# A change to a kernel

A Trainium2 kernel in raw Bass. Each change is traced through the code before it is run; then its result is given, and at the end why.

## The inputs

From the reference program:

~~~python
kernel_name = 'mk_vit_tower_cls_d2_tok_img512_r4_736758'
~~~

The reference program's inputs, by name, type and shape:

~~~text
x: float32 [64, 3, 176, 208]
cls_tok: float32 [1, 1, 128]
L0_tok_W: float32 [128, 768]
L0_tok_b: float32 [128]
L0_tok_cls_token: float32 [1, 1, 128]
L0_tok_pos_emb: float32 [1, 144, 1]
L0_attn_W_phi: float32 [8, 128, 16]
L0_attn_b_phi: float32 [8, 16]
L0_attn_W_e: float32 [8, 16, 16]
L0_attn_b_e: float32 [8, 16]
L0_attn_W_g: float32 [8, 16, 128]
L0_attn_g_bias: float32 [1, 128]
L0_attn_W_psi: float32 [8, 128, 16]
L0_attn_b_psi: float32 [8, 16]
L0_attn_W_h: float32 [8, 16, 128]
L0_attn_h_bias: float32 [1, 128]
L0_ffn_W: float32 [64, 128]
L0_ffn_B_param: float32 [64, 128]
L0_ffn_attn_cos: float32 [64, 128]
L0_ffn_attn_sin: float32 [64, 128]
L0_ffn_proj_cos_w: float32 [128, 64]
L0_ffn_proj_sin_w: float32 [128, 64]
L1_attn_Wq: float32 [128, 64]
L1_attn_bq: float32 [64]
L1_attn_Wk: float32 [128, 64]
L1_attn_bk: float32 [64]
L1_attn_Wv: float32 [128, 128]
L1_attn_bv: float32 [128]
L1_attn_gamma: float32 [128]
L1_attn_beta: float32 [128]
L1_ffn_ln1_g: float32 [128]
L1_ffn_ln1_b: float32 [128]
L1_ffn_Wq: float32 [128, 128]
L1_ffn_bq: float32 [128]
L1_ffn_Wk: float32 [128, 128]
L1_ffn_bk: float32 [128]
L1_ffn_Wv: float32 [128, 128]
L1_ffn_bv: float32 [128]
L1_ffn_Wo: float32 [128, 128]
L1_ffn_bo: float32 [128]
L1_ffn_gate_W: float32 [128, 8]
L1_ffn_gate_b: float32 [8]
L1_ffn_W1: float32 [8, 128, 512]
L1_ffn_b1: float32 [8, 512]
L1_ffn_W2: float32 [8, 512, 128]
L1_ffn_b2: float32 [8, 128]
~~~

## The kernel

This version passes the check below. Parts that the changes do not touch are left out, as marked.

~~~python
from contextlib import ExitStack
import numpy as np
import concourse.bass as bass
from concourse import mybir
ALU = mybir.AluOpType
ACT = mybir.ActivationFunctionType
F32 = mybir.dt.float32
I32 = mybir.dt.int32
I16 = mybir.dt.int16
AX = mybir.AxisListType.X
B, C, IH, IW = 64, 3, 176, 208
PS = 16
PW, PH = IH // PS, IW // PS
NPATCH = PW * PH
N = NPATCH + 2
D = 128
IMGS = 4
CHUNKS = B // IMGS
T = IMGS * N
HALF = T // 2
TT = 116
NT = T // TT
QA = 73
QB = N - QA
QS = ((0, QA), (QA, QB))
H, HD = 8, 16
E, FF = 8, 512
FC = FF // 128
DA = 64
NW = 64
NJ = 4
NI = NW // NJ
LUT = 1024
EPS = 1e-5
MASKED = -1e30
MAGIC = 12582912.0
LR_SCALE = H / (N * D)
TO_LUT = float(np.float32(LUT / (2.0 * np.pi)))
FROM_LUT = float(np.float32(2.0 * np.pi / LUT))
KB = 3
ROW = 2 * D + 2
MT = 256
TOKENS = B * N
REGION = TOKENS + MT
TILES = (TOKENS + E * (MT - 1)) // MT
TILES += -TILES % 4
NOWHERE = 16384
MINUS_PI = -3.1415925
TICKS = 2 * NI
EMB_PE = tuple(f"emb{m}" for m in range(IMGS))
EMB_DVE = ("cls", "emb01", "emb23")
FRONT_PE = ("h0", "x1T", "zg0", "zg1", "cross", "pT", "qT", "attn", "x2T")
FRONT_ACT = ("h0", "x1Ta", "x1Tb", "pT", "qT0", "qT1", "qT2", "qT3", "x2Ta", "x2Tb")
FRONT_DVE = ("bn1", "ln1", "x1", "zg0a", "zg0b", "zg1a", "zg1b", "masked", "wnew", "bnew", "h1", "bn2", "ln2", "x2")
FRONT_POOL = ("eps1", "rstd1", "hb", "eps2", "rstd2", "h1hold")
TRIG_DVE = tuple(f"{s}{g}" for g in range(NI) for s in ("k", "add", "and"))
TRIG_ACT = (*(f"{s}{g}" for g in range(NI) for s in ("cos", "sin")), "csT", "silu")
TRIG_PE = (*(f"{s}{g}" for g in range(NI) for s in ("mmcos", "mmsin")), "proj")
TRIG_POOL = ("h2",)
NORM_DVE = ("bn3", "ln3", "x3")
NORM_POOL = ("eps3", "rstd3", "hb3")
def softmax_steps(name):
    steps = []
    for i in range(IMGS):
        steps += [f"{name}0_{i}", f"{name}1_{i}"] + ([f"pv_{i - 1}"] if i else []) + [f"{name}2_{i}", f"{name}3_{i}"]
    return (*steps, f"pv_{IMGS - 1}")
BACK_PE = ("x3T", "q3", "k3", "s3", "v3a", "v3b", "pTa", "oT", "o3", "x4T", "q4", "k4", "v4",
           *(f"{s}_{r}" for r in range(2 * IMGS) for s in ("s4a", "s4b", "mT")), *softmax_steps("st"), "o4", "onT", "wo")
BACK_ACT = ("x3Ta", "x3Tb", "q3", "k3", "v3a", "v3b", "e3", "pTa", "pTb", "oT", "x4Ta", "x4Tb",
            "q4a", "q4b", "k4a", "k4b", "v4a", "v4b", *softmax_steps("exp"), "onTa", "onTb")
BACK_DVE = ("mask3a", "mask3b", "max3", "sub3", "sum3", "rec3", "p3", "y3",
            "bny", "lny", "zy", "h3", "bn4", "ln4", "x4",
            *(f"s4{h}_{r}" for r in range(2 * IMGS) for h in "ab"), "qm0", "qm1", "rsum", "on")
BACK_POOL = ("epsy", "rstdy", "eps4", "rstd4", "x4b", "kM")
ROUTE_PE = ("tT", "gate", "rank")
ROUTE_ACT = ("tTa", "tTb", "gexp")
ROUTE_DVE = ("y4", "bn5", "ln5", "z5", "t5", "glog", "gmax", "gsub",
             "gsum", "gemax", "grec", "gmask", "gscore", "gsmax", "goh", "gw",
             "slots", "slot", "pos", "index", "token", "next", "run")
ROUTE_POOL = ("eps5", "rstd5")
def value(steps, name, chunk):
    return chunk * len(steps) + steps.index(name) + 1
def need(engine, sem, steps, name, chunk):
    v = value(steps, name, chunk)
    if not isinstance(v, int) or v > 0:
        engine.wait_ge(sem, v)
def vit_tower(nc, x, cls_tok, tok_W, tok_b, tok_cls, tok_pos, W_phi, b_phi, W_e, b_e, W_g, g_bias, W_psi, b_psi,
              W_h, h_bias, ffn_W, ffn_B, ffn_cos, ffn_sin, pcos, psin, Wq3, bq3, Wk3, bk3, Wv3, bv3, gamma3, beta3,
              ln_g, ln_b, Wq4, bq4, Wk4, bk4, Wv4, bv4, Wo4, bo4, gate_W, gate_b, W1, b1, W2, b2, out, expert_rows,
              b1_cols):
    with ExitStack() as ctx:
        def sb(name, shape, dt=F32):
            return ctx.enter_context(nc.sbuf_tensor(name, shape, dt))
        def sem(name):
            return ctx.enter_context(nc.semaphore(name))
# ... lines 96 to 135 left out
        gate_row = sb("gate_row", [128, E])
        b1c = sb("b1c", [128, E, FC])
        before = sb("before", [TT, 128])
        patches = sb("patches", [2 * C * PS, 2, PW, IW])
        h0T = sb("h0T", [D, IMGS, N])
        h0_tok = sb("h0_tok", [TT, NT, D])
        hb_tok = h0_tok
        x1_room = sb("x1_room", [128, NT * D])
        x1_tok = x1_room[0:TT].rearrange("p (t d) -> p t d", t=NT)
        x1T = h0T[:, :, :].rearrange("d i n -> d (i n)")
        zg = sb("zg", [QA, 2, IMGS, 256])
        wnew = sb("wnew", [128, IMGS, 128])
        bnew = sb("bnew", [128, IMGS])
        pT = sb("pT", [128, T])
        tT = pT
        qT = x1T
        h1_tok = sb("h1_tok", [TT, NT, D])
        h1_hold = sb("h1_hold", [TT, NT, D])
        x2T = sb("x2T", [D, T])
        kbuf = sb("kbuf", [D, KB, 2, NJ, T], I16)
        trig_buf = sb("trig_buf", [D, 2, 2, NJ, T])
        trig = trig_buf[:, 0]
# ... lines 158 to 162 left out
        hid = sb("hid", [128, H * T])
        hidf = hid[:, :]
        q3T, k3T, oT, pTa = (hidf[0:n, T * i:T * i + T] for i, n in enumerate((128, 128, D, QA)))
        pTb = hidf[0:QB, 4 * T:4 * T + IMGS * QB]
        v3 = hidf[0:QA, 5 * T:5 * T + 2 * IMGS * D].rearrange("p (a i d) -> p a i d", a=2, i=IMGS)
        kM = hidf.rearrange("p (h k) -> p h k", h=H)
        q4T = sb("q4T", [128, 2, T])
        onT = q4T[:, 0]
        k4T = sb("k4T", [128, 2, T])
        o4T = k4T
        s3 = sb("s3", [QA, 2, IMGS, N])
        e3 = hidf[0:QA, 0:2 * IMGS * N].rearrange("p (a i k) -> p a i k", a=2, i=IMGS)
        p4 = [trig[0:QA, b].rearrange("p j k -> p (j k)").rearrange("p (t g j k) -> p t g j k", t=2, g=2, j=NJ)
              for b in range(2)]
        xT = sb("xT", [D, T])
        m3 = sb("m3", [QA, 2 * IMGS])
        sum3 = sb("sum3", [QA, 2 * IMGS])
        rec3 = sb("rec3", [QA, 2 * IMGS])
        y_tok = sb("y_tok", [TT, NT, D])
        z_tok = on_tok = y_tok
# ... lines 183 to 212 left out
        TB = 4
        tailf = [trig_buf[:, k].rearrange("p a j k -> p (a j k)") for k in range(2)]
        def tail(b, at, n):
            return tailf[b // 2][:, at + n * (b % 2):at + n * (b % 2) + n]
        tail_w = [tail(b, 0, 1024) for b in range(TB)]
        tail_rows = [tail(b, 2048, 2 * ROW).rearrange("p (a c) -> p a c", a=2) for b in range(TB)]
        tail_b2 = [tail(b, 3088, D) for b in range(TB)]
        tail_b1 = [tail(b, 3344, FC) for b in range(TB)]
        tail_tT = [tail(b, 3352, MT) for b in range(2)]
        tail_hid = [hidf[:, 1024 * b:1024 * b + 1024].rearrange("p (f k) -> p f k", f=FC) for b in range(2)]
        tail_out = [hidf[:, 2048 + MT * b:2048 + MT * b + MT].rearrange("p (a d) -> p a d", a=2) for b in range(2)]
        tail_ids = sb("tail_ids", [128, 2, 2], I32)
        pad_rows = sb("pad_rows", [128, ROW])
        pad_at = sb("pad_at", [128, 2])
        pad_slot = sb("pad_slot", [128, 2, E])
        pad_index = sb("pad_index", [128, 2, E], I32)
        region = sb("region", [1, E])
        cum = sb("cum", [1, E])
# ... lines 231 to 233 left out
        where = sb("where", [1, 4])
        where_i = sb("where_i", [1, TB, 2], I32)
        psum = ctx.enter_context(nc.psum_tensor("psum", [128, 8, 512], F32))
        acc_ps = psum[:, 0:2, :]
        fr = psum[:, 2:4, :]
        bk = psum[:, 4:8, :]
        fr_tok = fr[0:TT].rearrange("p a b -> p (a b)")[:, 0:NT * D]
        fr_flat = fr.rearrange("p a b -> p (a b)")
        bk_flat = bk.rearrange("p a b -> p (a b)")
        acc_flat = acc_ps.rearrange("p a b -> p (a b)")
        tile_hid_ps = bk[:, 0:2].rearrange("p a (f k) -> p (a f) k", f=2)
        tile_T_ps = [fr[:, b, 0:MT] for b in range(2)]
        tile_mm_ps = [bk[:, 2 + b, 0:MT] for b in range(2)]
        loaded_w = sem("weights_loaded")
        copied_w = sem("patch_weights_copied")
        su_pool = sem("setup_pool")
        su_dve = sem("setup_dve")
        su_pe = sem("setup_pe")
        su_act = sem("setup_act")
        x_loaded = [sem(f"{p}_images_loaded") for p in ("even", "odd")]
        e_pe, e_dve = sem("embed_pe"), sem("embed_dve")
        f_pe, f_act, f_dve, f_pool = sem("front_pe"), sem("front_act"), sem("front_dve"), sem("front_pool")
        t_pe, t_act, t_dve, t_pool = sem("trig_pe"), sem("trig_act"), sem("trig_dve"), sem("trig_pool")
        b_pe, b_act, b_dve, b_pool = sem("back_pe"), sem("back_act"), sem("back_dve"), sem("back_pool")
        n_dve, n_pool = sem("norm_dve"), sem("norm_pool")
        r_pe, r_act, r_dve, r_pool = sem("route_pe"), sem("route_act"), sem("route_dve"), sem("route_pool")
        routed = sem("rows_routed")
        scratch_set = sem("scratch_set")
        padded_at = sem("padding_rows_placed")
        tile_at, tile_loaded = sem("tile_placed"), [sem(f"tile_{b}_loaded") for b in range(TB)]
        tile_T, tile_tT = sem("tile_transposed"), sem("tile_transposed_out")
        tile_hid, tile_gelu, tile_mm = sem("tile_hidden"), sem("tile_gelu"), sem("tile_product")
        tile_ids, tile_done, tile_sum, place = sem("tile_tokens"), sem("tile_done"), sem("tile_sum"), sem("placing")
        stored = sem("stored")
        def row(ap, n=128):
            return ap.unsqueeze(0).to_broadcast([n, *ap.shape])
        W_all = W_g.rearrange("h e w -> (h e) w")
        loads = [
            (tokw_in, tok_W), (addend[:, 2:N], row(tok_pos[0, 1:NPATCH + 1, 0])),
            (su_col[:, 0:1], tok_b.unsqueeze(1)), (su_col[:, 1:2], cls_tok[0, 0].unsqueeze(1)),
# ... lines 274 to 308 left out
        LOADED = 16 * (len(loads) + len(padded))
        ZEROED = 6
        out_rows = out.rearrange("b n d -> (b n) d")
        dve_waited, pool_waited, sp_waited = sem("dve_waited"), sem("pool_waited"), sem("sync_waited")
        def take_waits(engine, waited):
            engine.sem_inc(waited, 1)
        def loads_of_tile(k, b):
            return 80 * (k // TB + 1) if isinstance(k, int) else 80 // TB * (k - b) + 80
        block = ctx.enter_context(nc.Block())
        @block.sync
        def _(sp):
            def load(m, c):
                if m < 2:
                    need(sp, e_pe, EMB_PE, f"emb{m + 2}", c - 1)
                else:
                    need(sp, e_pe, EMB_PE, f"emb{m - 2}", c)
                for q in range(2):
                    for ch in range(C):
                        at = C * PS * q + PS * ch
                        sp.dma_start(patches[at:at + PS, m % 2, :, 0:IW - q],
                                     x[IMGS * c + m, ch, :, q:IW].rearrange("(w r) k -> r w k", r=PS)
                                     ).then_inc(x_loaded[m % 2], 16)
            def body(i):
                for m in range(IMGS):
                    load(m, i + 2)
            load(0, 0)
            load(1, 0)
            with nc.allow_non_contiguous_dma(reason="bias columns, once"):
                for dst, src in loads:
                    sp.dma_start(dst, src).then_inc(loaded_w, 16)
            sp.wait_ge(su_dve, ZEROED)
            for dst, src in padded:
                sp.dma_start(dst, src).then_inc(loaded_w, 16)
            sp.wait_ge(su_act, 2)
            sp.dma_start(patch_w[C * PS:].rearrange("p a d -> p (a d)"), odd_w).then_inc(copied_w, 16)
            load(2, 0)
            load(3, 0)
            for m in range(IMGS):
                load(m, 1)
            with nc.allow_non_contiguous_dma(reason="16 bytes a partition, once"):
                sp.dma_start(b1_cols.rearrange("e p k -> p e k"), b1c[:, :, :]).then_inc(scratch_set, 16)
            sp.wait_ge(su_dve, SU_DVE)
            for a in range(2):
                sp.dma_start(expert_rows[E * REGION + 128 * a:E * REGION + 128 * a + 128],
# ... lines 353 to 355 left out
            with sp.Fori(2, CHUNKS - 2) as i:
                body(i)
            def load_tile(k, b, first):
                if not first:
                    sp.wait_ge(tile_mm, k - TB + 1)
                    take_waits(sp, sp_waited)
                    sp.wait_ge(tile_done, k - TB + 1)
                    take_waits(sp, sp_waited)
                sp.wait_ge(tile_at, k + 1)
                take_waits(sp, sp_waited)
                start = sp.value_load(where_i[0:1, b, 0:1], min_val=0, max_val=E * REGION)
                e = sp.value_load(where_i[0:1, b, 1:2], min_val=0, max_val=E - 1)
                loaded = tile_loaded[b]
                sp.dma_start(tail_rows[b], expert_rows[bass.ds(start, MT)].rearrange("(a p) c -> p a c", a=2)
                             ).then_inc(loaded, 16)
                sp.dma_start(tail_w[b][:, 0:FF], W1[bass.ds(e, 1)].rearrange("e d f -> d (e f)")).then_inc(loaded, 16)
                sp.dma_start(tail_w[b][:, FF:].rearrange("p (k d) -> p k d", k=FC),
                             W2[bass.ds(e, 1)].rearrange("e (k p) d -> p (e k) d", p=128)).then_inc(loaded, 16)
                sp.dma_start(tail_b1[b], b1_cols[bass.ds(e, 1)].rearrange("e p k -> p (e k)")).then_inc(loaded, 16)
                sp.dma_start(tail_b2[b], b2[bass.ds(e, 1)].to_broadcast([128, D])).then_inc(loaded, 16)
            sp.wait_ge(scratch_set, 48)
            sp.wait_ge(routed, 80 * CHUNKS + 16 * 2 * E)
            for b in range(TB):
                load_tile(b, b, True)
            with sp.Fori(1, TILES // TB) as i:
                for b in range(TB):
                    load_tile(TB * i + b, b, False)
            sp.wait_ge(stored, 32 * TILES)
        @block.gpsimd
        def _(pool):
            nc.gpsimd.memset(ident[:, :], 0.0).then_inc(su_pool, 1)
            nc.gpsimd.memset(block_mask[:, :], 1.0).then_inc(su_pool, 1)
            nc.gpsimd.memset(maskA[:, :], 0.0).then_inc(su_pool, 1)
            nc.gpsimd.memset(maskB[:, :], 0.0).then_inc(su_pool, 1)
# ... lines 390 to 399 left out
            for e in range(E):
                nc.gpsimd.memset(run[:, e:e + 1], float(REGION * e)).then_inc(su_pool, 1)
                nc.gpsimd.memset(region[:, e:e + 1], float(REGION * e)).then_inc(su_pool, 1)
            pool.wait_ge(su_pool, 6 + E + 5 + 2 * E)
            nc.gpsimd.affine_select(out=before[:, :], in_=before[:, :], compare_op=ALU.is_gt, fill=0.0, base=0,
                                    pattern=[[1, 128]], channel_multiplier=-1).then_inc(su_pool, 1)
# ... lines 406 to 408 left out
            nc.gpsimd.affine_select(out=bm, in_=bm, compare_op=ALU.is_ge, fill=0.0, base=0,
                                    pattern=[[-HD, H], [0, HD]], channel_multiplier=1).then_inc(su_pool, 1)
            pool.wait_ge(su_pool, 14 + 3 * E)
            nc.gpsimd.affine_select(out=bm, in_=bm, compare_op=ALU.is_ge, fill=0.0, base=HD - 1,
                                    pattern=[[HD, H], [0, HD]], channel_multiplier=-1).then_inc(su_pool, 1)
            nc.gpsimd.affine_select(out=maskA[:, :], in_=maskA[:, :], compare_op=ALU.is_ge, fill=MASKED, base=0,
                                    pattern=[[-1, QA]], channel_multiplier=1).then_inc(su_pool, 1)
            nc.gpsimd.affine_select(out=maskB[:, :], in_=maskB[:, :], compare_op=ALU.is_ge, fill=MASKED, base=QA,
                                    pattern=[[-1, N]], channel_multiplier=1).then_inc(su_pool, 1)
            nc.gpsimd.affine_select(out=head_mask[:, :], in_=head_mask[:, :], compare_op=ALU.is_ge, fill=0.0, base=0,
                                    pattern=[[-32, NJ]], channel_multiplier=1).then_inc(su_pool, 1)
            for g in range(2):
                nc.gpsimd.affine_select(out=head_neg[:, g], in_=head_neg[:, g], compare_op=ALU.not_equal, fill=-1.0,
                                        base=-HD - g, pattern=[[-32, NJ]], channel_multiplier=1).then_inc(su_pool, 1)
            pool.wait_ge(su_pool, 20 + 3 * E)
            nc.gpsimd.affine_select(out=head_mask[:, :], in_=head_mask[:, :], compare_op=ALU.is_ge, fill=0.0,
                                    base=HD - 1, pattern=[[32, NJ]], channel_multiplier=-1).then_inc(su_pool, 1)
            def ln(sem_in, steps_in, name, eps, c, sem_out, steps_out):
                need(pool, sem_in, steps_in, "ln" + name, c)
                take_waits(pool, pool_waited)
                nc.gpsimd.tensor_scalar(ve[name][:, :], mv[name][:, :, 1], EPS, 1.0, ALU.add,
                                        ALU.mult).then_inc(sem_out, 1)
                need(pool, sem_out, steps_out, "eps" + name, c)
                nc.gpsimd.tensor_tensor(rstd[name][:, :], ve[name][:, :], minus_half[:, :],
                                        ALU.pow).then_inc(sem_out, 1)
            def front(tick, c):
                if tick == 5:
                    ln(f_dve, FRONT_DVE, "1", EPS, c, f_pool, FRONT_POOL)
                if tick == 8:
                    need(pool, f_act, FRONT_ACT, "h0", c)
                    need(pool, f_dve, FRONT_DVE, "x1", c)
                    nc.gpsimd.tensor_tensor(hb_tok[:, :, :], h0_tok[:, :, :],
                                            hbias_row[0:TT].unsqueeze(1).to_broadcast([TT, NT, D]),
                                            ALU.add).then_inc(f_pool, 1)
                if tick == 13:
                    ln(f_dve, FRONT_DVE, "2", EPS, c, f_pool, FRONT_POOL)
            def hold(c):
                need(pool, f_dve, FRONT_DVE, "ln2", c)
                need(pool, t_pool, TRIG_POOL, "h2", c - 1)
                take_waits(pool, pool_waited)
                nc.gpsimd.tensor_copy(h1_hold[:, :, :], h1_tok[:, :, :]).then_inc(f_pool, 1)
            def trig_end(c):
                need(pool, t_act, TRIG_ACT, "silu", c)
                need(pool, f_pool, FRONT_POOL, "h1hold", c)
                nc.gpsimd.tensor_tensor(h2_tok[:, :, :], h1_hold[:, :, :], silu_tok[:, :, :],
                                        ALU.add).then_inc(t_pool, 1)
            def back(tick, c):
# ... lines 456 to 469 left out
                if tick == 18:
                    need(pool, b_act, BACK_ACT, "k4b", c)
                    take_waits(pool, pool_waited)
                    for h in range(H):
                        g, j = h // NJ, h % NJ
# ... lines 475 to 477 left out
            def route(tick, c):
                if tick == 9:
                    need(pool, r_dve, ROUTE_DVE, "run", c)
                    take_waits(pool, pool_waited)
                    for t in range(NT):
                        nc.gpsimd.indirect_dma_start(
                            out=expert_rows, out_offset=bass.IndirectOffsetOnAxis(ap=row_index[:, t:t + 1], axis=0),
                            in_=rows[:, t], in_offset=None).then_inc(routed, 16)
            pool.wait_ge(loaded_w, LOADED)
            pool.wait_ge(su_dve, SU_DVE)
            def body(i, fronts=True, trigs=True, backs=True, routes=True):
                for tick in range(TICKS):
                    if routes:
                        route(tick, i - 2)
                    if backs:
                        back(tick, i - 1)
                    if fronts:
                        front(tick, i + 1)
                if trigs:
                    trig_end(i)
                    ln(n_dve, NORM_DVE, "3", EPS, i, n_pool, NORM_POOL)
                if fronts:
                    hold(i + 1)
                if backs:
                    ln(r_dve, ROUTE_DVE, "5", EPS, i - 1, r_pool, ROUTE_POOL)
# ... lines 503 to 510 left out
            body(CHUNKS + 1, fronts=False, trigs=False, backs=False)
            pool.wait_ge(padded_at, 1)
            for a in range(2):
                for e in range(E):
# ... lines 515 to 517 left out
            def store_tile(k, b):
                pool.wait_ge(tile_done, k + 1)
                take_waits(pool, pool_waited)
                for a in range(2):
                    nc.gpsimd.indirect_dma_start(
                        out=out_rows, out_offset=bass.IndirectOffsetOnAxis(ap=tail_ids[:, b, a:a + 1], axis=0),
                        in_=tail_out[b][:, a], in_offset=None, bounds_check=TOKENS - 1,
                        oob_is_err=False).then_inc(stored, 16)
            with pool.Fori(0, TILES // 2) as i:
                for b in range(2):
                    store_tile(2 * i + b, b)
        @block.vector
        def _(dve):
            v = nc.vector
            v.memset(bd_we[:, :], 0.0).then_inc(su_dve, 1)
            v.memset(bq4c[:, :], 0.0).then_inc(su_dve, 1)
            v.memset(bk4c[:, :], 0.0).then_inc(su_dve, 1)
# ... lines 535 to 591 left out
            def stats(src, name, c, sem_d, steps):
                for t in range(NT):
                    i = v.bn_stats(bn[name][:, t], src[:, t])
                i.then_inc(sem_d, 1)
                need(dve, sem_d, steps, "bn" + name, c)
                take_waits(dve, dve_waited)
                for t in range(NT):
                    i = v.bn_aggr(mv[name][:, t], bn[name][:, t])
                i.then_inc(sem_d, 1)
            def normal(src, name, c, sem_d, steps, sem_p, steps_p, dst):
                need(dve, sem_d, steps, "ln" + name, c)
                need(dve, sem_p, steps_p, "rstd" + name, c)
                for t in range(NT):
                    i = v.tensor_scalar(dst[:, t], src[:, t], mv[name][:, t, 0:1], rstd[name][:, t:t + 1],
                                        ALU.subtract, ALU.mult)
                i.then_inc(sem_d, 1)
            def embed_out(c):
                need(dve, f_pe, FRONT_PE, "attn", c - 1)
                v.tensor_copy(h0T[:, :, 0:2], addend[:, 0:2].unsqueeze(1).to_broadcast([D, IMGS, 2])).then_inc(e_dve, 1)
                for k in range(2):
                    need(dve, e_pe, EMB_PE, f"emb{2 * k + 1}", c)
                    v.tensor_tensor(h0T[:, 2 * k:2 * k + 2, 2:N],
                                    fr[:, k, 0:2 * NPATCH].rearrange("d (p n) -> d p n", p=2),
                                    addend[:, 2:N].unsqueeze(1).to_broadcast([D, 2, NPATCH]),
                                    ALU.add).then_inc(e_dve, 1)
# ... lines 617 to 661 left out
            def trig_wrap(c, g):
                b = g % KB
                need(dve, t_dve, TRIG_DVE, f"k{g}", c)
                v.tensor_scalar(kbuf[:, b, 0], kbuf[:, b, 1], float(LUT // 4), None, ALU.add).then_inc(t_dve, 1)
                need(dve, t_dve, TRIG_DVE, f"add{g}", c)
                v.tensor_scalar(kbuf[:, b], kbuf[:, b], LUT - 1, None, ALU.bitwise_and).then_inc(t_dve, 1)
            def back(tick, c):
                s3v = s3[:, :, :, :].rearrange("p a i k -> p (a i) k")
                e3v = e3[:, :, :, :].rearrange("p a i k -> p (a i) k")
                if tick == 3:
                    need(dve, b_pe, BACK_PE, "s3", c)
                    v.tensor_tensor(s3[:, 0, :, 0:QA], bk[0:QA, 0, 0:IMGS * QA].rearrange("p (i k) -> p i k", i=IMGS),
                                    maskA[:, :].unsqueeze(1).to_broadcast([QA, IMGS, QA]), ALU.add).then_inc(b_dve, 1)
                    v.tensor_tensor(s3[0:QB, 1].rearrange("p (a i) k -> p a i k", a=2),
                                    bk[0:QB, 1:3, 0:HALF].rearrange("p a (i k) -> p a i k", i=2),
# ... lines 677 to 731 left out
            def softmax_end(c):
                need(dve, b_pe, BACK_PE, "o4", c)
                o4 = bk_flat[0:TT, 0:2 * NT * 128].rearrange("p (h k) -> p h k", k=32)
                v.reciprocal(r4[:, :], o4[:, :, HD]).then_inc(b_dve, 1)
                need(dve, b_dve, BACK_DVE, "rsum", c)
                v.tensor_tensor(on_tok[:, :, :].rearrange("p t (h k) -> p (t h) k", k=HD), o4[:, :, 0:HD],
                                r4[:, :].unsqueeze(2).to_broadcast([TT, NT * H, HD]), ALU.mult).then_inc(b_dve, 1)
            def norm_stats(c):
                need(dve, t_pool, TRIG_POOL, "h2", c)
                stats(h2_tok, "3", c, n_dve, NORM_DVE)
            def norm_out(c):
                need(dve, r_dve, ROUTE_DVE, "y4", c - 1)
                normal(h2_tok, "3", c, n_dve, NORM_DVE, n_pool, NORM_POOL, x3_tok)
            def y4_stats(c):
                need(dve, b_pe, BACK_PE, "wo", c)
                need(dve, b_pool, BACK_POOL, "x4b", c)
                v.tensor_tensor(y_tok[:, :, :].rearrange("p t d -> p (t d)"), bk_flat[0:TT, 1024:1024 + NT * D],
                                x4b_tok[:, :, :].rearrange("p t d -> p (t d)"), ALU.add).then_inc(r_dve, 1)
                need(dve, r_dve, ROUTE_DVE, "y4", c)
                stats(y_tok, "5", c, r_dve, ROUTE_DVE)
                need(dve, r_dve, ROUTE_DVE, "ln5", c)
                for t in range(NT):
                    i = v.scalar_tensor_tensor(out=z_tok[:, t], in0=y_tok[:, t], scalar=mv["5"][:, t, 0:1],
                                               in1=g5_row[0:TT], op0=ALU.subtract, op1=ALU.mult)
                i.then_inc(r_dve, 1)
            def t_out(c):
                need(dve, r_dve, ROUTE_DVE, "z5", c)
                need(dve, r_pool, ROUTE_POOL, "rstd5", c)
                for t in range(NT):
                    i = v.scalar_tensor_tensor(out=t_tok[:, t], in0=z_tok[:, t], scalar=rstd["5"][:, t:t + 1],
                                               in1=b5_row[0:TT], op0=ALU.mult, op1=ALU.add)
                i.then_inc(r_dve, 1)
            def route(tick, c):
                gmax, gsum, gemax, grec, gsmax = (gs[:, i] for i in range(5))
                def over(a):
                    return a.unsqueeze(2).to_broadcast([TT, NT, E])
# ... lines 768 to 804 left out
            def need_routed(eng, c):
                if not isinstance(c, int) or c > 0:
                    eng.wait_ge(routed, 80 * c)
            dve.wait_ge(su_dve, SU_DVE)
            def body(i, embeds=True, fronts=True, trigs=True, backs=True, routes=True):
                for tick in range(TICKS):
                    if routes:
                        route(tick, i - 2)
                    if backs:
                        back(tick, i - 1)
                    if fronts:
                        front(tick, i + 1)
                    if trigs and 2 <= tick < 2 * (NI - KB) + 2:
                        if tick % 2 == 0:
                            trig_steps(i, tick // 2 - 1 + KB)
                        else:
                            trig_wrap(i, tick // 2 - 1 + KB)
                for g in range(KB):
                    if fronts:
                        trig_steps(i + 1, g)
                        trig_wrap(i + 1, g)
                    if trigs and g == 0:
                        norm_stats(i)
                if backs:
                    softmax_end(i - 1)
                    y4_stats(i - 1)
                if trigs:
                    norm_out(i)
                if backs:
                    t_out(i - 1)
                if embeds:
                    embed_out(i + 2)
# ... lines 837 to 853 left out
            v.tensor_copy(pad_index[:, :, :], pad_slot[:, :, :]).then_inc(padded_at, 1)
            v.tensor_scalar(cum[:, :], cum[:, :], 1.0 / MT, (MT - 0.5) / MT - 0.5, ALU.mult, ALU.add).then_inc(place, 1)
            dve.wait_ge(place, 5)
            v.tensor_scalar(cum[:, :], cum[:, :], MAGIC, None, ALU.add).then_inc(place, 1)
# ... lines 858 to 862 left out
            def place_tile(k, b):
                at = 6 + E + PLACE * k
                dve.wait_ge(place, at)
                v.tensor_scalar(tile_no[:, :], tile_no[:, :], 1.0, None, ALU.add).then_inc(place, 1)
                dve.wait_ge(place, at + 1)
                v.tensor_scalar(past[:, :], cum[:, :], tile_no[:, 0:1], None, ALU.is_le).then_inc(place, 1)
                dve.wait_ge(place, at + 2)
                v.tensor_reduce(where[:, 0:1], past[:, :], AX, ALU.add).then_inc(place, 1)
                v.tensor_tensor(past_cum[:, :], past[:, :], cum[:, :], ALU.mult).then_inc(place, 1)
                dve.wait_ge(place, at + 4)
                v.tensor_reduce(where[:, 1:2], past_cum[:, :], AX, ALU.max).then_inc(place, 1)
                v.tensor_scalar(where[:, 3:4], where[:, 0:1], float(E - 1), None, ALU.min).then_inc(place, 1)
                dve.wait_ge(place, at + 6)
                v.tensor_tensor(where[:, 1:2], tile_no[:, :], where[:, 1:2], ALU.subtract).then_inc(place, 1)
                v.tensor_scalar(where[:, 2:3], where[:, 0:1], float(REGION), None, ALU.mult).then_inc(place, 1)
                dve.wait_ge(place, at + 8)
                v.scalar_tensor_tensor(out=where[:, 2:3], in0=where[:, 1:2], scalar=float(MT), in1=where[:, 2:3],
                                       op0=ALU.mult, op1=ALU.add).then_inc(place, 1)
                dve.wait_ge(place, at + 9)
                v.tensor_scalar(where_i[:, b, :], where[:, 2:4], float(E * REGION), None, ALU.min).then_inc(tile_at, 1)
                v.memset(past_cum[:, 0:1], 0.0).then_inc(place, 1)
            def tile_in(k, b, first):
                dve.wait_ge(tile_T, k + 1)
                if not first:
                    dve.wait_ge(tile_mm, k - 1)
                v.tensor_copy(tail_tT[b % 2], tile_T_ps[b % 2]).then_inc(tile_tT, 1)
                if not first:
                    dve.wait_ge(stored, 32 * (k - 1))
                v.tensor_copy(tail_ids[:, b % 2], tail_rows[b][:, :, 2 * D + 1]).then_inc(tile_ids, 1)
            def tile_end(k, b):
                dve.wait_ge(tile_mm, k + 1)
                out_b = tail_out[b % 2]
                v.tensor_tensor(out_b, tile_mm_ps[b % 2].rearrange("p (a d) -> p a d", a=2),
                                tail_b2[b].unsqueeze(1).to_broadcast([128, 2, D]), ALU.add).then_inc(tile_sum, 1)
                dve.wait_ge(tile_sum, k + 1)
                dve.wait_ge(tile_ids, k + 1)
                for a in range(2):
                    i = v.scalar_tensor_tensor(out=out_b[:, a], in0=out_b[:, a],
                                               scalar=tail_rows[b][:, a, 2 * D:2 * D + 1],
                                               in1=tail_rows[b][:, a, D:2 * D], op0=ALU.mult, op1=ALU.add)
                i.then_inc(tile_done, 1)
            def tile(k, b):
                tile_in(k, b, isinstance(k, int) and k < 2)
                if not isinstance(k, int) or k > 0:
                    tile_end(k - 1, (b - 1) % TB)
                dve.wait_ge(tile_loaded[b], loads_of_tile(k, b))
                place_tile(k + TB, b)
            for b in range(TB):
                place_tile(b, b)
            for b in range(TB):
                tile(b, b)
            with dve.Fori(1, TILES // TB) as i:
                for b in range(TB):
                    tile(TB * i + b, b)
            tile_end(TILES - 1, TB - 1)
        @block.scalar
        def _(act):
            a = nc.scalar
            act.wait_ge(su_pe, 1)
            pw = bk_flat[0:C * PS, 0:PS * D].rearrange("p (a q d) -> p a q d", q=2, d=D)
            a.activation(patch_w[0:C * PS], pw[:, :, 0], ACT.Copy).then_inc(su_act, 1)
            a.activation(odd_w.rearrange("p (a d) -> p a d", d=D), pw[:, :, 1], ACT.Copy).then_inc(su_act, 1)
            def evict_T(dst, flat, s):
                a.activation(dst[:, 0:4 * TT], flat[:, 0:4 * TT], ACT.Copy).then_inc(s, 1)
                a.activation(dst[:, 4 * TT:T], flat[:, 512:512 + TT], ACT.Copy).then_inc(s, 1)
            def halves(dst):
                return dst.rearrange("p (a k) -> p a k", a=2)
# ... lines 930 to 951 left out
            def trig_step(tick, c):
                g, cs = tick // 2, tick % 2
                s = ("mmcos", "mmsin")[cs]
                need(act, t_dve, TRIG_DVE, f"and{g}", c)
                if g >= 2:
                    need(act, t_pe, TRIG_PE, f"{s}{g - 2}", c)
                else:
                    need(act, t_pe, TRIG_PE, f"{s}{NI - 2 + g}", c - 1)
                    need(act, b_pe, BACK_PE, f"pv_{IMGS - 1}", c - 2)
                a.activation(trig_buf[:, g % 2, cs], kbuf[:, g % KB, cs], ACT.Sin, bias=MINUS_PI,
                             scale=FROM_LUT).then_inc(t_act, 1)
            def trig_end(c):
                need(act, t_pe, TRIG_PE, f"mmsin{NI - 1}", c)
                a.activation(halves(csT[:, :]), acc_ps[:, :, 0:HALF], ACT.Copy).then_inc(t_act, 1)
                need(act, t_pe, TRIG_PE, "proj", c)
                need(act, b_dve, BACK_DVE, "h3", c - 1)
                a.activation(silu_tok[:, :, :].rearrange("p t d -> p (t d)"), acc_flat[0:TT, 0:NT * D],
                             ACT.Silu).then_inc(t_act, 1)
            def back(tick, c):
# ... lines 971 to 978 left out
                if tick == 3:
                    need(act, b_pe, BACK_PE, "v3a", c)
                    a.activation(v3[:, 0].rearrange("p i d -> p (i d)"), bk[0:QA, 3, :], ACT.Copy).then_inc(b_act, 1)
                if tick == 4:
                    need(act, b_pe, BACK_PE, "v3b", c)
# ... lines 984 to 988 left out
                if tick == 9:
                    need(act, b_pe, BACK_PE, "pTa", c)
                    a.activation(halves(pTa), bk[0:QA, 0:2, 0:HALF], ACT.Copy).then_inc(b_act, 1)
                    a.activation(pTb[:, :], bk[0:QB, 2, 0:IMGS * QB], ACT.Copy).then_inc(b_act, 1)
                if tick == 10:
# ... lines 994 to 1013 left out
            def pv_out(i, c):
                need(act, b_pe, BACK_PE, f"pv_{i}", c)
                a.activation(o4T[:, :, N * i:N * i + N], acc_ps[:, i % 2, 0:2 * N].rearrange("p (g k) -> p g k", g=2),
                             ACT.Copy).then_inc(b_act, 1)
# ... lines 1018 to 1032 left out
            def route(tick, c):
                if tick == 5:
                    need(act, r_pe, ROUTE_PE, "tT", c)
                    evict_T(tT, bk_flat, r_act)
                if tick == 7:
                    need(act, r_dve, ROUTE_DVE, "gsub", c)
                    a.activation(ge[:, :, :], gl[:, :, :], ACT.Exp).then_inc(r_act, 1)
            act.wait_ge(loaded_w, LOADED)
            act.wait_ge(su_dve, SU_DVE)
            def body(i, fronts=True, trigs=True, backs=True, routes=True):
                for tick in range(TICKS):
                    if trigs:
                        trig_step(tick, i)
                    if backs:
                        back(tick, i - 1)
                    if routes:
                        route(tick, i - 2)
                    if fronts:
                        front(tick, i + 1)
                if trigs:
                    trig_end(i)
                if backs:
                    back_end(i - 1)
# ... lines 1056 to 1058 left out
            body(2)
            with act.Fori(3, CHUNKS - 1) as i:
                body(i)
            body(CHUNKS - 1, fronts=False)
            body(CHUNKS, fronts=False, trigs=False)
            body(CHUNKS + 1, fronts=False, trigs=False, backs=False)
            def gelu(k, b, first):
                if not first:
                    act.wait_ge(tile_mm, k - 1)
                for f in range(FC):
                    if f % 2 == 0:
                        act.wait_ge(tile_hid, 2 * k + f // 2 + 1)
                    a.activation(tail_hid[b % 2][:, f], tile_hid_ps[:, f], ACT.Gelu_apprx_tanh,
                                 bias=tail_b1[b][:, f:f + 1]).then_inc(tile_gelu, 1)
            for b in range(TB):
                gelu(b, b, b < 2)
            with act.Fori(1, TILES // TB) as i:
                for b in range(TB):
                    gelu(TB * i + b, b, False)
        @block.tensor
        def _(pe):
# ... lines 1080 to 1102 left out
            def transposed(src, flat):
                for t in range(NT):
                    at = TT * t if t < 4 else 512
                    i = tr(flat[:, at:at + TT], src[:, t], ident[0:TT, 0:TT])
                return i
            def tokens(src, flat):
                for t in range(NT):
                    i = tr(flat[0:TT, D * t:D * t + D], src[:, TT * t:TT * t + TT], ident[:, :])
                return i
            def embed(m, c):
                if m == 0:
                    need(pe, f_act, FRONT_ACT, "x2Tb", c - 1)
                pe.wait_ge(x_loaded[m % 2], 96 * (2 * c + m // 2 + 1))
                for k in range(PS // 2):
                    i = mm(fr[:, m // 2, NPATCH * (m % 2):NPATCH * (m % 2) + NPATCH], patch_w[:, k],
                           patches[:, m % 2, :, 2 * k:IW - 1:PS], start=(k == 0), stop=(k == PS // 2 - 1))
                i.then_inc(e_pe, 1)
# ... lines 1120 to 1182 left out
            def trig_end(c):
                need(pe, t_act, TRIG_ACT, "csT", c)
                for t in range(NT):
                    i = mm(acc_flat[0:TT, D * t:D * t + D], csT[:, TT * t:TT * t + TT], proj_w[:, :], start=True, stop=True)
                i.then_inc(t_pe, 1)
# ... lines 1188 to 1273 left out
            def scores(r, i, c):
                t, g = r // 2, r % 2
                k0, n = QS[t]
                at = N * i
                if i or t:
                    need(pe, b_act, BACK_ACT, f"exp{r - 2}_{i}" if t else f"exp{r + 2}_{i - 1}", c)
                else:
                    need(pe, b_dve, BACK_DVE, "qm1", c)
                for j in range(NJ):
                    k = mm(bk[0:n, 2 * g + j // 2, N * (j % 2):N * (j % 2) + N], kM[:, NJ * g + j, at + k0:at + k0 + n],
                           q4T[:, g, at:at + N], start=True, stop=True)
                k.then_inc(b_pe, 1)
            def weighted(i, c, trig_c):
                need(pe, b_act, BACK_ACT, f"exp3_{i}", c)
                if i >= 2:
                    need(pe, b_act, BACK_ACT, f"pv_{i - 2}", c)
                else:
                    need(pe, t_act, TRIG_ACT, "silu", trig_c)
                for g in range(2):
                    for t, (_, n) in enumerate(QS):
                        for j in range(NJ):
                            last = mm(acc_ps[32 * j:32 * j + 32, i % 2, N * g:N * g + N], v4[0:n, t, i, NJ * g + j],
                                      p4[i % 2][0:n, t, g, j], start=(t == 0), stop=(t == 1))
                last.then_inc(b_pe, 1)
# ... lines 1298 to 1344 left out
            def body(i, embeds=True, fronts=True, trigs=True, backs=True, routes=True):
                for tick in range(TICKS):
                    if backs:
                        back(tick, i - 1)
                    if routes:
                        route(tick, i - 2, i - 1 if backs else i - 2)
                    if fronts:
                        front(tick, i + 1)
                    if trigs:
                        trig_step(tick, i)
                def fill(k):
                    if k == 0 and trigs:
                        trig_end(i)
                    if k and embeds:
                        embed(k - 1, i + 2)
                if backs:
                    back_end(i - 1, i if trigs else i - 1, fill)
                else:
                    for k in range(IMGS + 1):
                        fill(k)
# ... lines 1365 to 1369 left out
            body(2)
            with pe.Fori(3, CHUNKS - 2) as i:
                body(i)
            body(CHUNKS - 2, embeds=False)
            body(CHUNKS - 1, embeds=False, fronts=False)
            body(CHUNKS, embeds=False, fronts=False, trigs=False)
            body(CHUNKS + 1, embeds=False, fronts=False, trigs=False, backs=False)
            def product(k, b):
                pe.wait_ge(tile_gelu, FC * (k + 1))
                for a in range(2):
                    for f in range(FC):
                        i = mm(tile_mm_ps[b % 2][:, D * a:D * a + D], tail_hid[b % 2][:, f, 128 * a:128 * a + 128],
                               tail_w[b][:, FF + D * f:FF + D * f + D], start=(f == 0), stop=(f == FC - 1))
                i.then_inc(tile_mm, 1)
            def tile(k, b):
                pe.wait_ge(tile_loaded[b], loads_of_tile(k, b))
                if not isinstance(k, int) or k >= 2:
                    pe.wait_ge(tile_tT, k - 1)
                for a in range(2):
                    i = tr(tile_T_ps[b % 2][:, 128 * a:128 * a + 128], tail_rows[b][:, a, 0:D], ident[:, :])
                i.then_inc(tile_T, 1)
                if not isinstance(k, int) or k > 0:
                    product(k - 1, (b - 1) % TB)
                pe.wait_ge(tile_tT, k + 1)
                for f in range(FC):
                    i = mm(tile_hid_ps[:, f], tail_w[b][:, 128 * f:128 * f + 128], tail_tT[b % 2], start=True, stop=True)
                    if f % 2:
                        i.then_inc(tile_hid, 1)
            for b in range(TB):
                tile(b, b)
            with pe.Fori(1, TILES // TB) as i:
                for b in range(TB):
                    tile(TB * i + b, b)
            product(TILES - 1, TB - 1)
PLACE = 10
SU_DVE = 46
POOL_SETUP = 21 + 3 * E
_INS = ['x', 'cls_tok', 'L0_tok_W', 'L0_tok_b', 'L0_tok_cls_token', 'L0_tok_pos_emb', 'L0_attn_W_phi', 'L0_attn_b_phi',
        'L0_attn_W_e', 'L0_attn_b_e', 'L0_attn_W_g', 'L0_attn_g_bias', 'L0_attn_W_psi', 'L0_attn_b_psi', 'L0_attn_W_h',
        'L0_attn_h_bias', 'L0_ffn_W', 'L0_ffn_B_param', 'L0_ffn_attn_cos', 'L0_ffn_attn_sin', 'L0_ffn_proj_cos_w',
# ... lines 1410 to 1413 left out
def kernel(**inputs):
# ... lines 1415 to 1420 left out
    for name in _INS:
        a = _np.ascontiguousarray(inputs[name])
        arrays[f"in_{name}_dram"] = a
        args.append(nc.dram_tensor(f"in_{name}_dram", a.shape, _mybir.dt.from_np(a.dtype), kind="ExternalInput").ap())
    args.append(nc.dram_tensor("out_0_dram", (B, N, D), F32, kind="ExternalOutput").ap())
    args.append(nc.dram_tensor("expert_rows", (E * REGION + MT, ROW), F32, kind="Internal").ap())
    args.append(nc.dram_tensor("b1_cols", (E, 128, FC), F32, kind="Internal").ap())
# ... lines 1428 to 1431 left out
~~~

## The check

Each version is built for the chip and then run in the instruction-level simulator with its race detector on. The run must end, and the outputs must be finite and agree with the reference within bounds. A version can fail by a data race, a semaphore race, a deadlock, NaN or inf, wrong values, a read of memory that it has not written, or a refusal by the build. The simulator fills memory that was never written with NaN and refuses most reads of bytes that still belong to an earlier tile.

## Change 1, to the kernel above

~~~diff
--- before.py
+++ after.py
@@ -37,7 +37,7 @@
 LR_SCALE = H / (N * D)
 TO_LUT = float(np.float32(LUT / (2.0 * np.pi)))
 FROM_LUT = float(np.float32(2.0 * np.pi / LUT))
-KB = 3
+KB = 4
 ROW = 2 * D + 2
 MT = 256
 TOKENS = B * N
@@ -143,7 +143,8 @@
         x1_room = sb("x1_room", [128, NT * D])
         x1_tok = x1_room[0:TT].rearrange("p (t d) -> p t d", t=NT)
         x1T = h0T[:, :, :].rearrange("d i n -> d (i n)")
-        zg = sb("zg", [QA, 2, IMGS, 256])
+        qk_room = sb("qk_room", [128, 4 * T])
+        zg = qk_room[0:QA, 0:2 * IMGS * 256].rearrange("p (a i k) -> p a i k", a=2, i=IMGS)
         wnew = sb("wnew", [128, IMGS, 128])
         bnew = sb("bnew", [128, IMGS])
         pT = sb("pT", [128, T])
@@ -166,9 +167,9 @@
         pTb = hidf[0:QB, 4 * T:4 * T + IMGS * QB]
         v3 = hidf[0:QA, 5 * T:5 * T + 2 * IMGS * D].rearrange("p (a i d) -> p a i d", a=2, i=IMGS)
         kM = hidf.rearrange("p (h k) -> p h k", h=H)
-        q4T = sb("q4T", [128, 2, T])
+        q4T = qk_room[:, 0:2 * T].rearrange("p (g k) -> p g k", g=2)
         onT = q4T[:, 0]
-        k4T = sb("k4T", [128, 2, T])
+        k4T = qk_room[:, 2 * T:4 * T].rearrange("p (g k) -> p g k", g=2)
         o4T = k4T
         s3 = sb("s3", [QA, 2, IMGS, N])
         e3 = hidf[0:QA, 0:2 * IMGS * N].rearrange("p (a i k) -> p a i k", a=2, i=IMGS)
@@ -220,8 +221,8 @@
         tail_b1 = [tail(b, 3344, FC) for b in range(TB)]
         tail_tT = [tail(b, 3352, MT) for b in range(2)]
         tail_hid = [hidf[:, 1024 * b:1024 * b + 1024].rearrange("p (f k) -> p f k", f=FC) for b in range(2)]
-        tail_out = [hidf[:, 2048 + MT * b:2048 + MT * b + MT].rearrange("p (a d) -> p a d", a=2) for b in range(2)]
-        tail_ids = sb("tail_ids", [128, 2, 2], I32)
+        tail_out = [hidf[:, 2048 + MT * b:2048 + MT * b + MT].rearrange("p (a d) -> p a d", a=2) for b in range(TB)]
+        tail_ids = sb("tail_ids", [128, TB, 2], I32)
         pad_rows = sb("pad_rows", [128, ROW])
         pad_at = sb("pad_at", [128, 2])
         pad_slot = sb("pad_slot", [128, 2, E])
@@ -241,7 +242,7 @@
         fr_flat = fr.rearrange("p a b -> p (a b)")
         bk_flat = bk.rearrange("p a b -> p (a b)")
         acc_flat = acc_ps.rearrange("p a b -> p (a b)")
-        tile_hid_ps = bk[:, 0:2].rearrange("p a (f k) -> p (a f) k", f=2)
+        tile_hid_ps = [(bk, acc_ps)[f // 2][:, f % 2, 0:MT] for f in range(FC)]
         tile_T_ps = [fr[:, b, 0:MT] for b in range(2)]
         tile_mm_ps = [bk[:, 2 + b, 0:MT] for b in range(2)]
         loaded_w = sem("weights_loaded")
@@ -523,9 +524,9 @@
                         out=out_rows, out_offset=bass.IndirectOffsetOnAxis(ap=tail_ids[:, b, a:a + 1], axis=0),
                         in_=tail_out[b][:, a], in_offset=None, bounds_check=TOKENS - 1,
                         oob_is_err=False).then_inc(stored, 16)
-            with pool.Fori(0, TILES // 2) as i:
-                for b in range(2):
-                    store_tile(2 * i + b, b)
+            with pool.Fori(0, TILES // TB) as i:
+                for b in range(TB):
+                    store_tile(TB * i + b, b)
         @block.vector
         def _(dve):
             v = nc.vector
@@ -881,17 +882,17 @@
                 dve.wait_ge(place, at + 9)
                 v.tensor_scalar(where_i[:, b, :], where[:, 2:4], float(E * REGION), None, ALU.min).then_inc(tile_at, 1)
                 v.memset(past_cum[:, 0:1], 0.0).then_inc(place, 1)
-            def tile_in(k, b, first):
+            def tile_in(k, b):
                 dve.wait_ge(tile_T, k + 1)
-                if not first:
-                    dve.wait_ge(tile_mm, k - 1)
+                if not isinstance(k, int) or k >= 2:
+                    dve.wait_ge(tile_hid, FC * (k - 1))
                 v.tensor_copy(tail_tT[b % 2], tile_T_ps[b % 2]).then_inc(tile_tT, 1)
-                if not first:
-                    dve.wait_ge(stored, 32 * (k - 1))
-                v.tensor_copy(tail_ids[:, b % 2], tail_rows[b][:, :, 2 * D + 1]).then_inc(tile_ids, 1)
+                if not isinstance(k, int):
+                    dve.wait_ge(stored, 32 * (k - TB + 1))
+                v.tensor_copy(tail_ids[:, b], tail_rows[b][:, :, 2 * D + 1]).then_inc(tile_ids, 1)
             def tile_end(k, b):
                 dve.wait_ge(tile_mm, k + 1)
-                out_b = tail_out[b % 2]
+                out_b = tail_out[b]
                 v.tensor_tensor(out_b, tile_mm_ps[b % 2].rearrange("p (a d) -> p a d", a=2),
                                 tail_b2[b].unsqueeze(1).to_broadcast([128, 2, D]), ALU.add).then_inc(tile_sum, 1)
                 dve.wait_ge(tile_sum, k + 1)
@@ -902,9 +903,9 @@
                                                in1=tail_rows[b][:, a, D:2 * D], op0=ALU.mult, op1=ALU.add)
                 i.then_inc(tile_done, 1)
             def tile(k, b):
-                tile_in(k, b, isinstance(k, int) and k < 2)
-                if not isinstance(k, int) or k > 0:
-                    tile_end(k - 1, (b - 1) % TB)
+                tile_in(k, b)
+                if not isinstance(k, int) or k >= 2:
+                    tile_end(k - 2, (b - 2) % TB)
                 dve.wait_ge(tile_loaded[b], loads_of_tile(k, b))
                 place_tile(k + TB, b)
             for b in range(TB):
@@ -914,6 +915,7 @@
             with dve.Fori(1, TILES // TB) as i:
                 for b in range(TB):
                     tile(TB * i + b, b)
+            tile_end(TILES - 2, TB - 2)
             tile_end(TILES - 1, TB - 1)
         @block.scalar
         def _(act):
@@ -1066,9 +1068,8 @@
                 if not first:
                     act.wait_ge(tile_mm, k - 1)
                 for f in range(FC):
-                    if f % 2 == 0:
-                        act.wait_ge(tile_hid, 2 * k + f // 2 + 1)
-                    a.activation(tail_hid[b % 2][:, f], tile_hid_ps[:, f], ACT.Gelu_apprx_tanh,
+                    act.wait_ge(tile_hid, FC * k + f + 1)
+                    a.activation(tail_hid[b % 2][:, f], tile_hid_ps[f], ACT.Gelu_apprx_tanh,
                                  bias=tail_b1[b][:, f:f + 1]).then_inc(tile_gelu, 1)
             for b in range(TB):
                 gelu(b, b, b < 2)
@@ -1376,30 +1377,38 @@
             body(CHUNKS + 1, embeds=False, fronts=False, trigs=False, backs=False)
             def product(k, b):
                 pe.wait_ge(tile_gelu, FC * (k + 1))
+                if not isinstance(k, int) or k >= 2:
+                    pe.wait_ge(tile_sum, k - 1)
                 for a in range(2):
                     for f in range(FC):
                         i = mm(tile_mm_ps[b % 2][:, D * a:D * a + D], tail_hid[b % 2][:, f, 128 * a:128 * a + 128],
                                tail_w[b][:, FF + D * f:FF + D * f + D], start=(f == 0), stop=(f == FC - 1))
                 i.then_inc(tile_mm, 1)
+            def hidden(k, b):
+                pe.wait_ge(tile_tT, k + 1)
+                for f in range(FC):
+                    if not isinstance(k, int) or k > 0:
+                        pe.wait_ge(tile_gelu, FC * (k - 1) + f + 1)
+                    mm(tile_hid_ps[f], tail_w[b][:, 128 * f:128 * f + 128], tail_tT[b % 2], start=True,
+                       stop=True).then_inc(tile_hid, 1)
             def tile(k, b):
+                if not isinstance(k, int) or k >= 1:
+                    hidden(k - 1, (b - 1) % TB)
                 pe.wait_ge(tile_loaded[b], loads_of_tile(k, b))
                 if not isinstance(k, int) or k >= 2:
                     pe.wait_ge(tile_tT, k - 1)
                 for a in range(2):
                     i = tr(tile_T_ps[b % 2][:, 128 * a:128 * a + 128], tail_rows[b][:, a, 0:D], ident[:, :])
                 i.then_inc(tile_T, 1)
-                if not isinstance(k, int) or k > 0:
-                    product(k - 1, (b - 1) % TB)
-                pe.wait_ge(tile_tT, k + 1)
-                for f in range(FC):
-                    i = mm(tile_hid_ps[:, f], tail_w[b][:, 128 * f:128 * f + 128], tail_tT[b % 2], start=True, stop=True)
-                    if f % 2:
-                        i.then_inc(tile_hid, 1)
+                if not isinstance(k, int) or k >= 2:
+                    product(k - 2, (b - 2) % TB)
             for b in range(TB):
                 tile(b, b)
             with pe.Fori(1, TILES // TB) as i:
                 for b in range(TB):
                     tile(TB * i + b, b)
+            hidden(TILES - 1, TB - 1)
+            product(TILES - 2, TB - 2)
             product(TILES - 1, TB - 1)
 PLACE = 10
 SU_DVE = 46
~~~

### Trace

1. Hunks in order.
 - `KB = 4`: a fourth slot in `kbuf`, the modulus `g % KB`, and the loop bounds on DVE.
 - `qk_room` [128, 2320] replaces `zg`, and `q4T` and `k4T` move into it. `onT` and `o4T` follow them.
 - `tail_out` has TB slots in `hidf`, and `tail_ids` has TB slots.
 - `tile_hid_ps` is a list: banks 4, 5 (`bk`) and banks 0, 1 (`acc_ps`), columns 0:256.
 - Pool store loop: step TB, slots by b.
 - DVE `tile_in`: waits on `tile_hid` and `stored`. `tile` runs `tile_end(k - 2)`, and there are two ends after the loop.
 - ACT `gelu`: one `tile_hid` wait per f.
 - PE: `product` waits on `tile_sum`, there is a new `hidden`, `tile(k)` runs `hidden(k-1)`, transposes k, `product(k-2)`, with three calls after the loop.

2. Numbers. NPATCH = 143, N = 145, T = 580. TOKENS = 9280; (9280 + 2040)//256 = 44, so TILES = 44 and TILES//TB = 11.

3. Space per partition. A kbuf slot is 2*4*580*2 = 9280 bytes more. `zg` 8192 + `q4T` 4640 + `k4T` 4640 becomes 9280, which is 8192 less. `tail_ids` adds 16. Net +1104 bytes; the total cannot be formed from the printed lines. `zg` uses 2048 of 2320 columns, so it fits and overlays both q4T and k4T. `tail_out` ends at 2048 + 1024 = 3072 of 4640 in `hidf`.

4. Does `zg` of chunk i+1 destroy q4T, onT or o4T of an earlier chunk? DVE writes zg in `front`. At the end of the body before, `y4_stats(i - 1)` does `need(dve, b_pe, BACK_PE, "wo", c)`, and PE completes matmuls in program order, so all reads of q4T, onT and o4T are done. That line closes this direction.

5. Does ACT write q4a over zg before PE has read it? ACT waits on b_pe "q4", which follows in PE order any `front` tick issued earlier. Pool's ticks put the "hb" work at 8 and ln "2" at 13, while kM after "k4b" is at 18, so cross (before x2) appears to precede q4. PE's `front` and `back` ticks are left out, so this stays likely and no fault is shown.

6. KB = 4. DVE steps run for `2 <= tick < 26`: tick 2 gives g = 4, slot 0, tick 24 gives g = 15, slot 3. The next chunk's g = 0..3 are written after the ticks. ACT and DVE both index with `g % KB`, and 16 % 4 = 0. The wait against ACT's old read sits in `trig_steps`, which is left out. Even with KB = 3, g = 0 of the next chunk had to follow g = 15, so no new wait cycle appears here.

7. Do banks 0 and 1 clash at `hidden(0)`? It follows PE's wait on `tile_loaded[0]`. That load follows `sp.wait_ge(routed, 80 * CHUNKS + ...)`, and the routing follows r_dve "run" of the last chunk. PE's own "wo" work follows the last pv_out. Old readers are finished. Each f has its own bank, and PE waits `tile_gelu >= FC*(k-1)+f+1`, so ACT's read of that bank is over. ACT waits `FC*k+f+1`. All clean.

8. Other PE buffers.
 - Transposes k into bank 2 + k%2 wait `tile_tT >= k-1`, so copy k-2 is done.
 - `tail_tT` slot at k waits `tile_hid >= 4(k-1)`, so hidden(k-2) is done.
 - product(k) into bank 6 + k%2 waits `tile_sum >= k-1`, so the DVE read of k-2 is done.
 - `tail_hid` slot: gelu(k) waits `tile_mm >= k-1`, so product(k-2) is done.

9. Deadlock by hand.
 - PE t0: T=1. DVE 0: tT=1.
 - PE t1: hidden(0) hid=4, T=2. ACT gelu=4. DVE 1: tT=2.
 - PE t2: hidden(1) hid=8, T=3, product(0) mm=1. DVE 2: hid>=4, tT=3, end(0) sum=1, done=1.
 - PE t3: hidden(2), T=4, product(1) mm=2. DVE 3: hid>=8, end(1) done=2.
 - SP load 4: mm>=1, done>=1, tile_at>=5 (placed in DVE 0).
 - PE t4: hidden(3) needs gelu 9..12, and gelu(2) needs mm>=1. product(2) needs sum>=1.
 - Middle, load 20: mm>=17, done>=17. product(16) is in PE t18 and end(16) in DVE 18; neither needs load 20.
 - End: DVE 43 ends 41, sum=42. hidden(43) needs tT>=44. product(42) needs gelu>=172, sum>=41. product(43) needs sum>=42. DVE then ends 42 and 43.
 No cycle.

10. Reload of tail slots: SP waits mm and done >= k-TB+1. `tile_end` waits `tile_ids`, and product waits gelu, so rows, weights, b1 and b2 of the old tile are read. `where_i[b]` is rewritten after `tile_loaded[b]` of tile k. Closed.

11. `stored`. Is `dve.wait_ge(stored, 32 * (k - TB + 1))` exact? Each `store_tile` issues two DMAs of +16 and waits only for `tile_done >= k+1`. Nothing makes the Pool wait for the previous store to finish.
 - Before: at tile_in(k), DVE had completed end(k-2). At most k-1 stores were issued, 32(k-1) increments, and the wait asked for all of them.
 - Now: at tile_in(k), DVE has completed end(k-3), from tile(k-1). Up to k-2 stores are issued, 32(k-2) increments; the wait asks for 32(k-3).
 At k = 4: end(0) ran in DVE 2 and end(1) in DVE 3. Stores 0 and 1 can both be in flight, 64 increments possible, and the wait is for 32.

12. Can the surplus meet the wait? The Trainium skill's DMA page says a DMA's 16 engines finish independently and each posts +1. It warns that two DMAs in flight on one semaphore let the later one's early completions fill the count, asking for one semaphore per slot. So part of store 1 can stand in for part of store 0. Same Pool queue is no answer: the page states that nothing orders DMAs across the 16 engines.

13. What the wait protects: `v.tensor_copy(tail_ids[:, b], ...)` at k = 4 overwrites slot 0, the offset list that store 0 reads. No other line orders that read: `tile_done` precedes the store, and SP's final `stored` wait comes at the end. The rewrite of `tail_out[0]` by end(4) happens in DVE 6 after stored>=96 of at most 128, so it has one tile of margin.

14. Do other DMA counts tolerate a surplus? `tile_loaded` is one semaphore per slot, reloaded only after consumption. `x_loaded` is split by parity, and each load waits for the embed that freed the slot. `need_routed` asks 80*c, what earlier chunks issued. Each printed one is exact, so the `stored` wait is the first inexact one.

15. Weighing. Steps 7 to 10 show matmul pipelining, banks and progress sound. The overlay and `kbuf` rest partly on unseen ticks but show no fault. The one fault found is the `stored` wait, reached at k = 4 in the first trip of DVE's `Fori(1, 11)`: different increments can meet it. A checker of semaphores should report it before any data effect. The doubt is whether it treats stores from one Pool queue as completing in order, in which case the version would pass. The forecast is a semaphore race.

Verdict before the run: it fails with a semaphore race (chance of passing: 36 in 100).

### Result

The version failed with a semaphore race.

~~~text
SemaphoreRace: DVE (I-4329) waits for semaphore $145 stored >= 32, which can be met by Pool (I-1318) (incremented it to 16), Pool (I-1321) (incremented it to 32) and also by Pool (I-1328) (incremented it to 48), Pool (I-1331) (incremented it to 64): on hardware the wait may pass after either.
~~~

## Trying a fix

Steps 11 to 13 found this. DVE's wait for `stored` >= 32 at k = 4 needs store 0, Pool I-1318 and I-1321 (16, 32); store 1, I-1328 and I-1331 (48, 64), can fill it. Each slot needs its own semaphore, SP's final wait included.

~~~diff
--- before.py
+++ after.py
@@ -266,5 +266,5 @@
         tile_hid, tile_gelu, tile_mm = sem("tile_hidden"), sem("tile_gelu"), sem("tile_product")
         tile_ids, tile_done, tile_sum, place = sem("tile_tokens"), sem("tile_done"), sem("tile_sum"), sem("placing")
-        stored = sem("stored")
+        stored = [sem(f"tile_{b}_stored") for b in range(TB)]
         def row(ap, n=128):
             return ap.unsqueeze(0).to_broadcast([n, *ap.shape])
@@ -382,5 +382,6 @@
                 for b in range(TB):
                     load_tile(TB * i + b, b, False)
-            sp.wait_ge(stored, 32 * TILES)
+            for b in range(TB):
+                sp.wait_ge(stored[b], 32 * (TILES // TB))
         @block.gpsimd
         def _(pool):
@@ -524,5 +525,5 @@
                         out=out_rows, out_offset=bass.IndirectOffsetOnAxis(ap=tail_ids[:, b, a:a + 1], axis=0),
                         in_=tail_out[b][:, a], in_offset=None, bounds_check=TOKENS - 1,
-                        oob_is_err=False).then_inc(stored, 16)
+                        oob_is_err=False).then_inc(stored[b], 16)
             with pool.Fori(0, TILES // TB) as i:
                 for b in range(TB):
@@ -889,5 +890,5 @@
                 v.tensor_copy(tail_tT[b % 2], tile_T_ps[b % 2]).then_inc(tile_tT, 1)
                 if not isinstance(k, int):
-                    dve.wait_ge(stored, 32 * (k - TB + 1))
+                    dve.wait_ge(stored[b], 32 // TB * (k - b))
                 v.tensor_copy(tail_ids[:, b], tail_rows[b][:, :, 2 * D + 1]).then_inc(tile_ids, 1)
             def tile_end(k, b):
~~~

At tile k of slot b, exactly k//TB stores have been issued on `stored[b]`, and `32 // TB * (k - b)` asks for all their increments. The slot's next store follows this wait through `tile_done`, so nothing surplus can meet it. SP's four waits for 352 total the old 1408. Three more semaphores are taken, whose total rests on printed names and looks below the 256 on the core, of which some are reserved. A hidden data race or wrong value in the later tiles is the remaining risk. Chance of passing: 88 in 100.

The patched version passed the check.

The run confirms that four per-slot semaphores clear the race and that no second fault hid behind it in the simulator; the patched version was not run on a chip. The patch cures the fault and gives up no printed overlap. "Each slot needs its own semaphore" is too strong: at `tile_in(k)` at most k - 2 stores exist, so waiting for `32 * (k - 2)` on the single `stored` would also be exact, but would hold DVE for newer stores.

## Why change 1 failed

The deciding rule comes from the Trainium skill's DMA page: the engines of a DMA finish independently, and a later DMA's early increments can fill the count. In the earlier kernel `tile_end(k - 1)` ran inside `tile(k)`, so at `tile_in(k)` at most k - 1 stores existed and `32 * (k - 1)` asked for all of them.

A chip could be harmed: such a wait may pass while one engine still owes its share of store 0, and `tail_out[0]` can then be rewritten while that engine reads it (not run). Harm to `tail_ids[:, 0]` is less sure, since a GPSIMD core computes the descriptors of store 0 and may have read the list before store 1 posts anything.

The trace in hindsight. The forecast before the first run was right. Step 11 decided it by counting 32(k-2) possible increments against 32(k-3) asked, and step 12 tied the surplus to the skill's rule.

Step 13 is false in "it has one tile of margin". At DVE 6 the wait is for 96 of 128, and some of the 32 that may be missing can be store 0's: a lagging engine may still owe its share of store 0 while other engines have already posted theirs for stores 1 to 3. So `tail_out[0]` was not protected either. In the patched version the wait on `stored[0]` in `tile_in(4)` precedes `tile_end(4)` and covers both buffers.

Steps 5 and 6 rested partly on left-out lines (`front`, `back`, `trig_steps`); step 5 inferred PE's order from Pool's ticks. Step 14's word on `need_routed` rested on left-out lines too, since only its definition is printed and not its calls. Step 15's doubt, whether the checker takes one Pool queue's stores as completing in order, is settled by the message: it does not.

To carry over. When a change deepens a pipeline whose DMAs share one semaphore, recount at each wait how many increments can already have been issued; if that exceeds the number asked for, and the surplus increments are not ordered after the ones that the wait counts, the wait identifies no particular DMA and does not guard the buffers behind it.
